# Reordering of the tensor, scalar and vector engine work inside one GRU segment of the two-group pipelined GNN kernel

A Trainium2 kernel in raw Bass, reviewed for correctness before it was run.

## The reference

~~~python
import numpy as np
import jax
import jax.numpy as jnp
def _softmax(x, axis=-1):
    return jax.nn.softmax(x, axis=axis)
def _gelu(x):
    return jax.nn.gelu(x, approximate=True)
def _silu(x):
    return jax.nn.silu(x)
def _sigmoid(x):
    return jax.nn.sigmoid(x)
def _layernorm(x, axis=-1, eps=1e-05):
    m = jnp.mean(x, axis=axis, keepdims=True)
    v = jnp.var(x, axis=axis, keepdims=True)
    return (x - m) / jnp.sqrt(v + eps)
def _scatter_add(tgt, idx, src, axis=0):
    return tgt.at[idx].add(src)
def _segment_sum(src, seg, n):
    return jax.ops.segment_sum(src, seg, n)
kernel_name = 'mk_adj_preln_d1_adj_r2_3c8eb3'
def setup_inputs(seed: int=0):
    np.random.seed(seed)
    _w = jnp.asarray
    def _rec_inputs():
        import jax
        import jax.numpy as jnp
        _gk = jax.random.key(seed)
        x = 7.22e-05 + 1 * jax.random.normal(jax.random.fold_in(_gk, 1), (32, 256, 256), jnp.float32)
        _a = jax.random.bernoulli(jax.random.fold_in(_gk, 2), 0.015625, (256, 256))
        _a = jnp.logical_or(_a, jnp.swapaxes(_a, -1, -2))
        _a = jnp.logical_or(_a, jnp.eye(256, dtype=bool))
        _af = _a.astype(jnp.float32)
        _af = _af * jax.random.uniform(jax.random.fold_in(_gk, 3), (256, 256), jnp.float32, 0.05, 0.00390622)
        adj = _af
        return (x, adj)
    x, adj = _rec_inputs()
    def _L0_gnn_setup():
        import jax, jax.numpy as jnp
        import numpy as np
        B, N, D, T = (64, 128, 256, 3)
        def _lin(v, W, b):
            return jnp.einsum('...i,oi->...o', v, W) + b
        key = jax.random.key(seed)
        ks = jax.random.split(key, 12)
        s2 = 1.0 / np.sqrt(2 * D)
        s1 = 1.0 / np.sqrt(D)
        return {'x': jax.random.normal(ks[0], (B, N, D), jnp.float32), 'in_mat': jax.random.uniform(ks[1], (N, N), jnp.float32) / N, 'out_mat': jax.random.uniform(ks[2], (N, N), jnp.float32) / N, 'w3_w': jax.random.normal(ks[3], (D, 2 * D), jnp.float32) * s2, 'w3_b': jnp.zeros((D,), jnp.float32), 'u3_w': jax.random.normal(ks[4], (D, D), jnp.float32) * s1, 'u3_b': jnp.zeros((D,), jnp.float32), 'w4_w': jax.random.normal(ks[5], (D, 2 * D), jnp.float32) * s2, 'w4_b': jnp.zeros((D,), jnp.float32), 'w5_w': jax.random.normal(ks[6], (D, 2 * D), jnp.float32) * s2, 'w5_b': jnp.zeros((D,), jnp.float32), 'u5_w': jax.random.normal(ks[7], (D, D), jnp.float32) * s1, 'u5_b': jnp.zeros((D,), jnp.float32)}
    _L0_gnn_all = _L0_gnn_setup()
    _L0_gnn_in = {k: v for k, v in _L0_gnn_all.items() if k in ('w3_w', 'w3_b', 'u3_w', 'u3_b', 'w4_w', 'w4_b', 'w5_w', 'w5_b', 'u5_w', 'u5_b')}
    del _L0_gnn_all
    return {'x': x, 'adj': adj, 'L0_gnn_w3_w': _L0_gnn_in['w3_w'], 'L0_gnn_w3_b': _L0_gnn_in['w3_b'], 'L0_gnn_u3_w': _L0_gnn_in['u3_w'], 'L0_gnn_u3_b': _L0_gnn_in['u3_b'], 'L0_gnn_w4_w': _L0_gnn_in['w4_w'], 'L0_gnn_w4_b': _L0_gnn_in['w4_b'], 'L0_gnn_w5_w': _L0_gnn_in['w5_w'], 'L0_gnn_w5_b': _L0_gnn_in['w5_b'], 'L0_gnn_u5_w': _L0_gnn_in['u5_w'], 'L0_gnn_u5_b': _L0_gnn_in['u5_b']}
def reference(x, adj, L0_gnn_w3_w, L0_gnn_w3_b, L0_gnn_u3_w, L0_gnn_u3_b, L0_gnn_w4_w, L0_gnn_w4_b, L0_gnn_w5_w, L0_gnn_w5_b, L0_gnn_u5_w, L0_gnn_u5_b):
    import jax
    import jax.numpy as jnp
    def _L0_gnn_ref(x, in_mat, out_mat, w3_w, w3_b, u3_w, u3_b, w4_w, w4_b, w5_w, w5_b, u5_w, u5_b):
        import jax, jax.numpy as jnp
        import numpy as np
        B, N, D, T = (64, 128, 256, 3)
        def _lin(v, W, b):
            return jnp.einsum('...i,oi->...o', v, W) + b
        h = x
        for _ in range(T):
            a_in = jnp.einsum('nm,bmd->bnd', in_mat, h)
            a_out = jnp.einsum('nm,bmd->bnd', out_mat, h)
            av = jnp.concatenate([a_in, a_out], axis=-1)
            z = jax.nn.sigmoid(_lin(av, w3_w, w3_b) + _lin(h, u3_w, u3_b))
            r = jax.nn.sigmoid(_lin(av, w4_w, w4_b) + _lin(h, u3_w, u3_b))
            hv = jnp.tanh(_lin(av, w5_w, w5_b) + _lin(r * h, u5_w, u5_b))
            h = (1.0 - z) * h + z * hv
        return h
    h = jnp.maximum(_layernorm(x, axis=-1), 0.0)
    x = x + _L0_gnn_ref(h, adj, adj, L0_gnn_w3_w, L0_gnn_w3_b, L0_gnn_u3_w, L0_gnn_u3_b, L0_gnn_w4_w, L0_gnn_w4_b, L0_gnn_w5_w, L0_gnn_w5_b, L0_gnn_u5_w, L0_gnn_u5_b)
    return x
_drawn_inputs = setup_inputs
def setup_inputs(seed=0):
    import zlib
    import numpy as np
    out = dict(_drawn_inputs(seed))
    spreads = {'L0_gnn_w3_b': (0.0, 0.586),
     'L0_gnn_u3_b': (0.0, 0.511),
     'L0_gnn_w4_b': (0.0, 0.8),
     'L0_gnn_w5_b': (0.0, 0.1),
     'L0_gnn_u5_b': (0.0, 0.1)}
    factors = {'L0_gnn_w4_w': 6.146}
    for name, (base, spread) in spreads.items():
        noise = np.random.default_rng([zlib.crc32(name.encode()), seed]).standard_normal(out[name].shape)
        drawn = base * np.exp(spread * noise) if base else spread * noise
        out[name] = jnp.asarray(drawn.astype(out[name].dtype))
    for name, factor in factors.items():
        out[name] = (out[name] * factor).astype(out[name].dtype)
    return out
~~~

## The kernel before

This version passed the check below.

~~~python
from contextlib import ExitStack
import concourse.bass as bass
from concourse import mybir
F32 = mybir.dt.float32
F32R = mybir.dt.float32r
ALU = mybir.AluOpType
ACT = mybir.ActivationFunctionType
P = 128
EPS = 1e-5
ADJ, U3, W4, W5, W34, U5 = range(6)
def gnn_kernel(nc, x, adj, w3_w, w3_b, u3_w, u3_b, w4_w, w4_b, w5_w, w5_b, u5_w, u5_b, out):
    NBATCH, N, D = x.shape
    STEPS = 3
    GB = 512 // N
    ROWS = GB * N
    KC = D // P
    NCH = N // P
    RB = GB * NCH
    GROUPS = NBATCH // GB
    PAIRS = GROUPS // 2
    SEGS = 2 * STEPS
    LAST = PAIRS * SEGS - 1
    BK = 32
    BP = P // BK
    assert D == 256 and N == 256 and GROUPS % 2 == 0
    x_rows = x.rearrange("(g b) (p c) d -> g p b (c d)", b=GB, c=NCH)
    out_rows = out.rearrange("(g b) (p c) d -> g p b (c d)", b=GB, c=NCH)
    with ExitStack() as ctx:
        def sb(name, shape, dt=F32):
            return ctx.enter_context(nc.sbuf_tensor(name, shape, dt))
        def psum(name, shape):
            return ctx.enter_context(nc.psum_tensor(name, shape, F32))
        def sem(name):
            return ctx.enter_context(nc.semaphore(name))
        ident = sb("ident", [P, P])
        neg_half = sb("neg_half", [P, RB])
        warm = sb("warm", [P, 1])
        w_nat = {k: sb(f"{k}_nat", [P, KC, 2 * D]) for k in ("w3", "w4", "w5")}
        u_nat = {k: sb(f"{k}_nat", [P, KC, D]) for k in ("u3", "u5")}
        adj_nat = sb("adj_nat", [P, NCH, N])
        w_sum = {k: sb(f"{k}_sum", [P, KC, D]) for k in ("w3", "w4", "w5")}
        w_diff = sb("w_diff", [P, KC, D])
        mat_hi = sb("mat_hi", [P, 6, KC, D], F32R)
        mat_lo = sb("mat_lo", [P, 6, KC, D], F32R)
        bias_rows = sb("bias_rows", [5 * KC, P])
        bias_cols = sb("bias_cols", [P, 5 * KC])
        bias_z = sb("bias_z", [P, KC])
        bias_r = sb("bias_r", [P, KC])
        bias_h = sb("bias_h", [P, KC])
        x_in = [sb(f"x_in{q}", [P, RB, D]) for q in range(2)]
        x_keep = [sb(f"x_keep{q}", [P, RB, D]) for q in range(2)]
        normed = [sb(f"normed{q}", [P, RB, D]) for q in range(2)]
        nat_hi = [sb(f"nat_hi{q}", [P, RB, D], F32R) for q in range(2)]
        nat_lo = [sb(f"nat_lo{q}", [P, RB, D], F32R) for q in range(2)]
        hT = [sb(f"hT{q}", [P, KC, ROWS]) for q in range(2)]
        hT_hi = [sb(f"hT_hi{q}", [P, KC, ROWS], F32R) for q in range(2)]
        hT_lo = [sb(f"hT_lo{q}", [P, KC, ROWS], F32R) for q in range(2)]
        y_out = [sb(f"y_out{q}", [P, RB, D]) for q in range(2)]
        a_hi = sb("a_hi", [P, KC, ROWS], F32R)
        a_lo = sb("a_lo", [P, KC, ROWS], F32R)
        r = sb("r", [P, KC, ROWS])
        rh = sb("rh", [P, KC, ROWS])
        rh_hi = sb("rh_hi", [P, KC, ROWS], F32R)
        rh_lo = sb("rh_lo", [P, KC, ROWS], F32R)
        z = sb("z", [P, KC, ROWS])
        hv = sb("hv", [P, KC, ROWS])
        delta = sb("delta", [P, KC, ROWS])
        blocks = sb("blocks", [P, BP, KC, RB, BK])
        moved = sb("moved", [P, BP, KC, RB, BK])
        bounce = nc.dram_tensor("bounce", [P, BP, KC * RB * BK], F32, kind="Internal").ap()
        stats = sb("stats", [P, RB, 6])
        mean2 = sb("mean2", [P, RB])
        mdiff = sb("mdiff", [P, RB])
        msq = sb("msq", [P, RB])
        m2sum = sb("m2sum", [P, RB])
        mean = sb("mean", [P, RB])
        var = sb("var", [P, RB])
        rstd = sb("rstd", [P, RB])
        ps_a = psum("ps_a", [P, KC, ROWS])
        ps_r = psum("ps_r", [P, KC, ROWS])
        ps_h = psum("ps_h", [P, KC, ROWS])
        ps_t = psum("ps_t", [P, 2, ROWS])
        loaded = {k: sem(f"{k}_loaded") for k in ("adj", "u3", "w4", "w5", "w3", "u5")}
        b_loaded = sem("b_loaded")
        x_loaded = [sem("x_loaded_a"), sem("x_loaded_b")]
        y_free = [sem("y_free_a"), sem("y_free_b")]
        ident_zero = sem("ident_zero")
        ident_ready = sem("ident_ready")
        w_summed = sem("w_summed")
        mat_turned = sem("mat_turned")
        mat_hi_ready = sem("mat_hi_ready")
        mat_ready = sem("mat_ready")
        bias_turned = sem("bias_turned")
        bias_copied = sem("bias_copied")
        bias_ready = sem("bias_ready")
        tables_in = sem("tables_in")
        agg_done = sem("agg_done")
        r_pre_done = sem("r_pre_done")
        z_pre_done = sem("z_pre_done")
        hv_pre_done = sem("hv_pre_done")
        a_hi_ready = sem("a_hi_ready")
        a_split = sem("a_split")
        r_ready = sem("r_ready")
        z_ready = sem("z_ready")
        hv_ready = sem("hv_ready")
        rh_ready = sem("rh_ready")
        rh_hi_ready = sem("rh_hi_ready")
        rh_split = sem("rh_split")
        delta_ready = sem("delta_ready")
        zdelta_ready = sem("zdelta_ready")
        hT_new = sem("hT_new")
        hT_hi_ready = sem("hT_hi_ready")
        hT_split = sem("hT_split")
        nat_hi_ready = sem("nat_hi_ready")
        nat_split = sem("nat_split")
        blocks_ready = sem("blocks_ready")
        bounced = sem("bounced")
        moved_in = sem("moved_in")
        turned = sem("turned")
        turn_taken = sem("turn_taken")
        stat_step = sem("stat_step")
        rstd_ready = sem("rstd_ready")
        normed_ready = sem("normed_ready")
        y_ready = sem("y_ready")
        x_kept = [sem("x_kept_a"), sem("x_kept_b")]
        def seg(pair, j):
            return pair * SEGS + j
        def new_group(pair, j):
            return 2 * pair + (1 if j == 0 else 2)
        STAT_STEPS = 6
        def triple(pe, dst, st_hi, st_lo, mv_hi, mv_lo, first, last):
            pe.matmul(dst, st_hi, mv_hi, start=first, stop=False, skip_group_check=True)
            pe.matmul(dst, st_hi, mv_lo, start=False, stop=False, skip_group_check=True)
            return pe.matmul(dst, st_lo, mv_hi, start=False, stop=last, skip_group_check=True)
        def product(pe, dst, mat, o, mv_hi, mv_lo, k, first, last):
            cols = slice(o * P, (o + 1) * P)
            return triple(pe, dst[:, o, :], mat_hi[:, mat, k, cols], mat_lo[:, mat, k, cols],
                          mv_hi[:, k, :], mv_lo[:, k, :], first, last)
        def mat_bank(i):
            return (ps_r, ps_h, ps_t)[i // 2][:, i % 2, :].rearrange("p (k o) -> p k o", k=KC)
        def moved_chunk(k):
            return moved[:, :, k].rearrange("p q b f -> p b q f")
        def chunk(t, k):
            return t[:, :, k * P:(k + 1) * P].rearrange("p b (q f) -> p b q f", f=BK)
        def bits(t):
            return t.bitcast(F32)
        block = ctx.enter_context(nc.Block())
        @block.sync
        def _(sp):
            def batches(t):
                return t[:].rearrange("p (b c) d -> p b (c d)", b=GB)
            for q in range(2):
                sp.sem_inc(y_free[q], 16)
            sp.dma_start(batches(x_in[0]), x_rows[0]).then_inc(x_loaded[0], 16)
            sp.dma_start(adj_nat[:], adj.rearrange("(p c) m -> p c m", c=NCH)).then_inc(loaded["adj"], 16)
            for k, w, t in (("u3", u3_w, u_nat["u3"]), ("w4", w4_w, w_nat["w4"]), ("w5", w5_w, w_nat["w5"]),
                            ("w3", w3_w, w_nat["w3"]), ("u5", u5_w, u_nat["u5"])):
                sp.dma_start(t[:], w.rearrange("(c p) d -> p c d", p=P)).then_inc(loaded[k], 16)
            sp.dma_start(batches(x_in[1]), x_rows[1]).then_inc(x_loaded[1], 16)
            def load_next(pair, q):
                sp.wait_ge(x_kept[q], pair + 1)
                sp.dma_start(batches(x_in[q]), x_rows[2 * (pair + 1) + q]).then_inc(x_loaded[q], 16)
            def store(pair, q):
                sp.wait_ge(y_ready, 2 * pair + q + 1)
                sp.dma_start(out_rows[2 * pair + q], batches(y_out[q])).then_inc(y_free[q], 16)
            def move_blocks(s):
                for k in range(KC):
                    sp.wait_ge(blocks_ready, 2 * s + k + 1)
                    sp.dma_start(bounce[:, :, k * RB * BK:(k + 1) * RB * BK],
                                 blocks[:, :, k].rearrange("p w b f -> p w (b f)")).then_inc(bounced, 16)
                sp.wait_ge(bounced, 16 * KC * (s + 1))
                for w in range(BP):
                    sp.dma_start(moved[w * BK:(w + 1) * BK].rearrange("i q k b f -> i q (k b f)"),
                                 bounce.rearrange("(q i) w e -> w i q e", i=BK)[w]).then_inc(moved_in, 16)
            def segment(pair, j, more=True):
                s, q = seg(pair, j), j % 2
                move_blocks(s - 1)
                if j in (2, 3) and more:
                    load_next(pair, q)
                if j == SEGS - 1:
                    store(pair, 0)
                if j == 0:
                    store(pair - 1, 1)
            with sp.Fori(0, PAIRS - 1) as pair:
                for j in range(1, SEGS):
                    segment(pair, j)
                segment(pair + 1, 0)
            for j in range(1, SEGS):
                segment(PAIRS - 1, j, more=False)
            for b in range(GB):
                sp.wait_ge(y_ready, GROUPS + b)
                sp.dma_start(out_rows[GROUPS - 1][:, b], batches(y_out[1])[:, b]).then_inc(y_free[1], 16)
            sp.wait_ge(y_free[0], 16 * (PAIRS + 1))
            sp.wait_ge(y_free[1], 16 * (PAIRS + GB))
        @block.gpsimd
        def _(pool):
            nc.gpsimd.memset(ident[:], 0.0).then_inc(ident_zero, 1)
            pool.wait_ge(ident_zero, 1)
            nc.gpsimd.affine_select(out=ident[:], in_=ident[:], compare_op=ALU.not_equal, fill=1.0, base=0,
                                    pattern=[[-1, P]], channel_multiplier=1).then_inc(ident_ready, 1)
            nc.gpsimd.memset(neg_half[:], -0.5).then_inc(ident_ready, 1)
            pool.wait_ge(ident_ready, 2)
            with pool.Fori(0, GROUPS) as group:
                pool.wait_ge(stat_step, group * STAT_STEPS + STAT_STEPS)
                nc.gpsimd.tensor_tensor(rstd[:], var[:], neg_half[:], ALU.pow).then_inc(rstd_ready, 1)
        @block.tensor
        def _(pe):
            def turn_matrix(i, rows):
                for k in range(KC):
                    for o in range(KC):
                        t = pe.transpose(mat_bank(i)[:, k, o * P:(o + 1) * P], rows(o, k), ident[:])
                t.then_inc(mat_turned, 1)
            def turn_new(group, q):
                pe.wait_ge(normed_ready, group + 1)
                for k in range(KC):
                    for b in range(RB):
                        t = pe.transpose(ps_t[:, k, b * P:(b + 1) * P], normed[q][:, b, k * P:(k + 1) * P], ident[:])
                    t.then_inc(turned, 1)
            def turn_last():
                pe.wait_ge(turn_taken, 2 * GROUPS)
                pe.wait_ge(hT_new, 2 * LAST + 2)
                for b in range(RB):
                    for k in range(KC):
                        at = (b % 2) * D + k * P
                        t = pe.transpose(ps_t[:, b // 2, at:at + P], hT[1][:, k, b * P:(b + 1) * P], ident[:])
                    if b % 2 == 1:
                        t.then_inc(turned, 1)
            def segment(pair, j, tail=True, new=False):
                s, q = seg(pair, j), j % 2
                start = not tail
                if tail:
                    pe.wait_ge(a_split, 2 * s)
                else:
                    pe.wait_ge(mat_ready, ADJ + 1)
                    pe.wait_ge(bias_copied, 1)
                for c in range(KC):
                    pe.wait_ge(nat_split, 2 * s + c + 1)
                    cols = slice(c * P, (c + 1) * P)
                    for b in range(GB):
                        for m in range(NCH):
                            mm = triple(pe, ps_a[:, c, b * N:(b + 1) * N],
                                        nat_hi[q][:, b * NCH + m, cols], nat_lo[q][:, b * NCH + m, cols],
                                        mat_hi[:, ADJ, m, :], mat_lo[:, ADJ, m, :], m == 0, m == NCH - 1)
                    mm.then_inc(agg_done, 1)
                if start:
                    pe.wait_ge(w_summed, 2)
                    turn_matrix(W5, lambda o, k: w_sum["w5"][:, o, k * P:(k + 1) * P])
                    pe.wait_ge(mat_ready, U3 + 1)
                pe.wait_ge(hT_split, 2 * s + 2)
                if tail:
                    pe.wait_ge(z_ready, 2 * s)
                for o in range(KC):
                    for k in range(KC):
                        product(pe, ps_r, U3, o, hT_hi[q], hT_lo[q], k, k == 0, False)
                if start:
                    pe.wait_ge(mat_ready, W4 + 1)
                for o in range(KC):
                    for k in range(KC):
                        if o == 0:
                            pe.wait_ge(a_split, 2 * s + k + 1)
                        mm = product(pe, ps_r, W4, o, a_hi, a_lo, k, False, k == KC - 1)
                    mm.then_inc(r_pre_done, 1)
                if tail:
                    pe.wait_ge(hv_ready, 2 * s)
                else:
                    pe.wait_ge(turn_taken, 2)
                    pe.wait_ge(w_summed, 4)
                    turn_matrix(W34, lambda o, k: w_diff[:, o, k * P:(k + 1) * P])
                    pe.wait_ge(loaded["u5"], 16)
                    turn_matrix(U5, lambda o, k: u_nat["u5"][:, o, k * P:(k + 1) * P])
                    pe.wait_ge(mat_ready, W5 + 1)
                for o in range(KC):
                    for k in range(KC):
                        product(pe, ps_h, W5, o, a_hi, a_lo, k, k == 0, False)
                if start:
                    pe.wait_ge(mat_ready, W34 + 1)
                for o in range(KC):
                    pe.wait_ge(r_ready, 2 * s + o + 1)
                    for k in range(KC):
                        mm = product(pe, ps_r, W34, o, a_hi, a_lo, k, False, k == KC - 1)
                    mm.then_inc(z_pre_done, 1)
                if start:
                    pe.wait_ge(mat_ready, U5 + 1)
                if new:
                    group = new_group(pair, j)
                    pe.wait_ge(turn_taken, 2 * group)
                    turn_new(group, 1 - q)
                for o in range(KC):
                    for k in range(KC):
                        if o == 0:
                            pe.wait_ge(rh_split, 2 * s + k + 1)
                        mm = product(pe, ps_h, U5, o, rh_hi, rh_lo, k, False, k == KC - 1)
                    mm.then_inc(hv_pre_done, 1)
            pe.wait_ge(ident_ready, 1)
            pe.wait_ge(b_loaded, 5 * 16)
            pe.transpose(ps_a[:, 0, 0:5 * KC], bias_rows[:], ident[0:5 * KC, 0:5 * KC]).then_inc(bias_turned, 1)
            pe.wait_ge(loaded["adj"], 16)
            turn_matrix(ADJ, lambda o, k: adj_nat[:, o, k:N:NCH])
            pe.wait_ge(loaded["u3"], 16)
            turn_matrix(U3, lambda o, k: u_nat["u3"][:, o, k * P:(k + 1) * P])
            turn_new(0, 0)
            pe.wait_ge(w_summed, 1)
            turn_matrix(W4, lambda o, k: w_sum["w4"][:, o, k * P:(k + 1) * P])
            segment(0, 0, tail=False, new=True)
            with pe.Fori(0, PAIRS - 1) as pair:
                for j in range(1, SEGS):
                    segment(pair, j, new=j == SEGS - 1)
                segment(pair + 1, 0, new=True)
            for j in range(1, SEGS):
                segment(PAIRS - 1, j)
            turn_last()
        @block.scalar
        def _(act):
            def split_new(group, q):
                act.wait_ge(normed_ready, group + 1)
                nc.scalar.activation(nat_hi[q][:], normed[q][:], ACT.Relu).then_inc(nat_hi_ready, 2)
            def take_new(q, group):
                for k in range(KC):
                    act.wait_ge(turned, 2 * group + k + 1)
                    nc.scalar.activation(hT_hi[q][:, k, :], ps_t[:, k, :], ACT.Relu).then_inc(hT_hi_ready, 1)
                    nc.scalar.activation(hT[q][:, k, :], ps_t[:, k, :], ACT.Relu).then_inc(turn_taken, 1)
            def split_matrix(i):
                act.wait_ge(mat_turned, i + 1)
                nc.scalar.activation(mat_hi[:, i], mat_bank(i), ACT.Copy).then_inc(mat_hi_ready, 1)
            def keep_x(pair, q, s):
                act.wait_ge(zdelta_ready, 2 * (s - 1))
                act.wait_ge(normed_ready, 2 * pair + q + 1)
                act.wait_ge(x_loaded[q], 16 * (pair + 1))
                nc.scalar.activation(x_keep[q][:], x_in[q][:], ACT.Copy).then_inc(x_kept[q], 1)
            def segment(pair, j, tail=True, new=False, more=True):
                s, q = seg(pair, j), j % 2
                last_step = j in (0, SEGS - 1)
                if j in (2, 3):
                    keep_x(pair, q, s)
                for c in range(KC):
                    act.wait_ge(agg_done, 2 * s + c + 1)
                    nc.scalar.activation(a_hi[:, c, :], ps_a[:, c, :], ACT.Copy).then_inc(a_hi_ready, 1)
                if not tail:
                    split_matrix(W5)
                if tail and not last_step:
                    act.wait_ge(hT_new, 2 * s)
                    nc.scalar.activation(hT_hi[1 - q][:], hT[1 - q][:], ACT.Copy).then_inc(hT_hi_ready, 2)
                if tail:
                    act.wait_ge(rh_ready, 2 * s)
                for o in range(KC):
                    act.wait_ge(r_pre_done, 2 * s + o + 1)
                    nc.scalar.activation(r[:, o, :], ps_r[:, o, :], ACT.Sigmoid,
                                         bias=bias_r[:, o:o + 1]).then_inc(r_ready, 1)
                if not tail:
                    split_matrix(W34)
                    split_matrix(U5)
                for c in range(KC):
                    act.wait_ge(rh_ready, 2 * s + c + 1)
                    nc.scalar.activation(rh_hi[:, c, :], rh[:, c, :], ACT.Copy).then_inc(rh_hi_ready, 1)
                if tail and not last_step:
                    act.wait_ge(moved_in, 16 * BP * s)
                    for k in range(KC):
                        nc.scalar.activation(chunk(nat_hi[1 - q], k), moved_chunk(k),
                                             ACT.Copy).then_inc(nat_hi_ready, 1)
                if not tail:
                    split_new(1, 1)
                if j >= SEGS - 2 and more:
                    split_new(2 * (pair + 1) + q, q)
                if tail:
                    act.wait_ge(zdelta_ready, 2 * s)
                for o in range(KC):
                    act.wait_ge(z_pre_done, 2 * s + o + 1)
                    nc.scalar.activation(z[:, o, :], ps_r[:, o, :], ACT.Sigmoid,
                                         bias=bias_z[:, o:o + 1]).then_inc(z_ready, 1)
                if new:
                    if tail:
                        act.wait_ge(blocks_ready, 2 * s)
                    take_new(1 - q, new_group(pair, j))
                for o in range(KC):
                    act.wait_ge(hv_pre_done, 2 * s + o + 1)
                    nc.scalar.activation(hv[:, o, :], ps_h[:, o, :], ACT.Tanh,
                                         bias=bias_h[:, o:o + 1]).then_inc(hv_ready, 1)
            for i, b in enumerate((w3_b, u3_b, w4_b, w5_b, u5_b)):
                act.dma_start(bias_rows[i * KC:(i + 1) * KC, :], b.rearrange("(c p) -> c p", p=P)).then_inc(b_loaded, 16)
            act.wait_ge(ident_ready, 2)
            nc.scalar.activation(warm[:], neg_half[:, 0:1], ACT.Sigmoid).then_inc(tables_in, 1)
            split_matrix(ADJ)
            split_matrix(U3)
            split_new(0, 0)
            take_new(0, 0)
            split_matrix(W4)
            act.wait_ge(bias_ready, 3)
            segment(0, 0, tail=False, new=True)
            with act.Fori(0, PAIRS - 1) as pair:
                for j in range(1, SEGS):
                    segment(pair, j, new=j == SEGS - 1)
                segment(pair + 1, 0, new=True)
            for j in range(1, SEGS):
                segment(PAIRS - 1, j, more=False)
        @block.vector
        def _(dve):
            def measure(group, pair, q):
                step = lambda n: group * STAT_STEPS + n
                dve.wait_ge(x_loaded[q], 16 * (pair + 1))
                for b in range(RB):
                    last = nc.vector.bn_stats(stats[:, b, :], x_in[q][:, b, :])
                last.then_inc(stat_step, 1)
                dve.wait_ge(stat_step, step(1))
                nc.vector.tensor_tensor(mean2[:], stats[:, :, 1], stats[:, :, 4], ALU.add)
                nc.vector.tensor_tensor(mdiff[:], stats[:, :, 1], stats[:, :, 4], ALU.subtract)
                nc.vector.tensor_tensor(m2sum[:], stats[:, :, 2], stats[:, :, 5], ALU.add).then_inc(stat_step, 1)
                dve.wait_ge(stat_step, step(2))
                nc.vector.tensor_tensor(msq[:], mdiff[:], mdiff[:], ALU.mult).then_inc(stat_step, 1)
                nc.vector.tensor_scalar(mean[:], mean2[:], 0.5, None, ALU.mult).then_inc(stat_step, 1)
                dve.wait_ge(stat_step, step(4))
                nc.vector.tensor_scalar(msq[:], msq[:], 0.25, EPS, ALU.mult, ALU.add).then_inc(stat_step, 1)
                dve.wait_ge(stat_step, step(5))
                nc.vector.scalar_tensor_tensor(out=var[:], in0=m2sum[:], scalar=1.0 / D, in1=msq[:],
                                               op0=ALU.mult, op1=ALU.add).then_inc(stat_step, 1)
            def normalise(group, q):
                dve.wait_ge(rstd_ready, group + 1)
                for b in range(RB):
                    last = nc.vector.tensor_scalar(normed[q][:, b, :], x_in[q][:, b, :], mean[:, b:b + 1],
                                                   rstd[:, b:b + 1], ALU.subtract, ALU.mult)
                last.then_inc(normed_ready, 1)
            def split_new(group, q, s):
                dve.wait_ge(normed_ready, group + 1)
                dve.wait_ge(nat_hi_ready, 2 * s + 2)
                nc.vector.scalar_tensor_tensor(out=nat_lo[q][:], in0=normed[q][:], scalar=0.0, in1=bits(nat_hi[q][:]),
                                               op0=ALU.max, op1=ALU.subtract).then_inc(nat_split, 2)
            def split_matrix(i):
                dve.wait_ge(mat_hi_ready, i + 1)
                nc.vector.tensor_tensor(mat_lo[:, i], mat_bank(i), bits(mat_hi[:, i]),
                                        ALU.subtract).then_inc(mat_ready, 1)
            def take_new(q, s, group):
                for k in range(KC):
                    dve.wait_ge(hT_hi_ready, 2 * s + k + 1)
                    dve.wait_ge(turn_taken, 2 * group + k + 1)
                    nc.vector.tensor_tensor(hT_lo[q][:, k, :], hT[q][:, k, :], bits(hT_hi[q][:, k, :]),
                                            ALU.subtract).then_inc(hT_split, 1)
            def make_delta(s, q, c):
                dve.wait_ge(hv_ready, 2 * s + c + 1)
                nc.vector.tensor_tensor(delta[:, c, :], hv[:, c, :], hT[q][:, c, :],
                                        ALU.subtract).then_inc(delta_ready, 1)
            def make_zdelta(s, c):
                dve.wait_ge(delta_ready, 2 * s + c + 1)
                nc.vector.tensor_tensor(delta[:, c, :], z[:, c, :], delta[:, c, :],
                                        ALU.mult).then_inc(zdelta_ready, 1)
            def make_state(s, q, c):
                dve.wait_ge(zdelta_ready, 2 * s + c + 1)
                nc.vector.tensor_tensor(hT[q][:, c, :], hT[q][:, c, :], delta[:, c, :],
                                        ALU.add).then_inc(hT_new, 1)
            def split_a(s, c):
                dve.wait_ge(a_hi_ready, 2 * s + c + 1)
                nc.vector.tensor_tensor(a_lo[:, c, :], ps_a[:, c, :], bits(a_hi[:, c, :]),
                                        ALU.subtract).then_inc(a_split, 1)
            def split_state(s, q):
                dve.wait_ge(hT_hi_ready, 2 * s + 2)
                nc.vector.tensor_tensor(hT_lo[q][:], hT[q][:], bits(hT_hi[q][:]), ALU.subtract).then_inc(hT_split, 2)
            def make_blocks(s, q, k):
                dve.wait_ge(hT_new, 2 * s + k + 1)
                nc.vector.transpose(blocks[:, :, k].rearrange("p w b f -> p b w f"),
                                    hT[q][:, k, :].rearrange("p (b w i) -> p b w i", b=RB,
                                                             i=BK)).then_inc(blocks_ready, 1)
            def take_state(s, q):
                dve.wait_ge(moved_in, 16 * BP * (s - 1))
                for k in range(KC):
                    dve.wait_ge(nat_hi_ready, 2 * s + k + 1)
                    nc.vector.tensor_tensor(chunk(nat_lo[q], k), moved_chunk(k), chunk(bits(nat_hi[q][:]), k),
                                            ALU.subtract).then_inc(nat_split, 1)
            def add_x(pair, q, s):
                dve.wait_ge(y_free[q], 16 * (pair + 1))
                dve.wait_ge(moved_in, 16 * BP * (s + 1))
                for k in range(KC):
                    last = nc.vector.tensor_tensor(chunk(y_out[q], k), moved_chunk(k), chunk(x_keep[q], k), ALU.add)
                last.then_inc(y_ready, 1)
            def add_x_last():
                dve.wait_ge(y_free[1], 16 * PAIRS)
                for b in range(GB):
                    dve.wait_ge(turned, 2 * GROUPS + b + 1)
                    nc.vector.tensor_tensor(y_out[1][:, NCH * b:NCH * (b + 1), :],
                                            ps_t[:, b, :].rearrange("p (c d) -> p c d", d=D),
                                            x_keep[1][:, NCH * b:NCH * (b + 1), :], ALU.add).then_inc(y_ready, 1)
            def segment(pair, j, tail=True, new=False, more=True):
                s, q = seg(pair, j), j % 2
                last_step = j in (0, SEGS - 1)
                if tail:
                    make_delta(s - 1, 1 - q, 0)
                    make_zdelta(s - 1, 0)
                    make_state(s - 1, 1 - q, 0)
                    split_a(s, 0)
                    make_delta(s - 1, 1 - q, 1)
                    make_blocks(s - 1, 1 - q, 0)
                    split_a(s, 1)
                    make_zdelta(s - 1, 1)
                    make_state(s - 1, 1 - q, 1)
                    make_blocks(s - 1, 1 - q, 1)
                else:
                    for c in range(KC):
                        split_a(s, c)
                    split_matrix(W5)
                    measure(1, 0, 1)
                    normalise(1, 1)
                if tail and not last_step:
                    split_state(s + 1, 1 - q)
                for c in range(KC):
                    dve.wait_ge(r_ready, 2 * s + c + 1)
                    nc.vector.tensor_tensor(rh[:, c, :], r[:, c, :], hT[q][:, c, :], ALU.mult).then_inc(rh_ready, 1)
                if not tail:
                    split_matrix(W34)
                    split_matrix(U5)
                for c in range(KC):
                    dve.wait_ge(rh_hi_ready, 2 * s + c + 1)
                    nc.vector.tensor_tensor(rh_lo[:, c, :], rh[:, c, :], bits(rh_hi[:, c, :]),
                                            ALU.subtract).then_inc(rh_split, 1)
                if not tail:
                    split_new(1, 1, 1)
                if j in (3, 4) and more:
                    measure(2 * (pair + 1) + 1 - q, pair + 1, 1 - q)
                    normalise(2 * (pair + 1) + 1 - q, 1 - q)
                if tail and not last_step:
                    take_state(s + 1, 1 - q)
                elif tail:
                    add_x(pair if j else pair - 1, 1 - q, s - 1)
                if j >= SEGS - 2 and more:
                    split_new(2 * (pair + 1) + q, q, seg(pair + 1, q))
                if new:
                    take_new(1 - q, s + 1, new_group(pair, j))
            def sum_halves(k):
                dve.wait_ge(loaded[k], 16)
                nc.vector.tensor_tensor(w_sum[k][:], w_nat[k][:, :, 0:D], w_nat[k][:, :, D:2 * D],
                                        ALU.add).then_inc(w_summed, 1)
            measure(0, 0, 0)
            dve.wait_ge(bias_turned, 1)
            nc.vector.tensor_copy(bias_cols[:], ps_a[:, 0, 0:5 * KC]).then_inc(bias_copied, 1)
            dve.wait_ge(bias_copied, 1)
            b_w3, b_u3, b_w4, b_w5, b_u5 = (bias_cols[:, i * KC:(i + 1) * KC] for i in range(5))
            nc.vector.tensor_tensor(bias_z[:], b_w3, b_u3, ALU.add).then_inc(bias_ready, 1)
            nc.vector.tensor_tensor(bias_r[:], b_w4, b_u3, ALU.add).then_inc(bias_ready, 1)
            nc.vector.tensor_tensor(bias_h[:], b_w5, b_u5, ALU.add).then_inc(bias_ready, 1)
            normalise(0, 0)
            split_matrix(ADJ)
            split_matrix(U3)
            sum_halves("w4")
            split_new(0, 0, 0)
            sum_halves("w5")
            take_new(0, 0, 0)
            sum_halves("w3")
            split_matrix(W4)
            dve.wait_ge(w_summed, 3)
            nc.vector.tensor_tensor(w_diff[:], w_sum["w3"][:], w_sum["w4"][:], ALU.subtract).then_inc(w_summed, 1)
            segment(0, 0, tail=False, new=True)
            with dve.Fori(0, PAIRS - 1) as pair:
                for j in range(1, SEGS):
                    segment(pair, j, new=j == SEGS - 1)
                segment(pair + 1, 0, new=True)
            for j in range(1, SEGS):
                segment(PAIRS - 1, j, more=False)
            for c in range(KC):
                make_delta(LAST, 1, c)
                make_zdelta(LAST, c)
                make_state(LAST, 1, c)
            add_x_last()
_INS = ["x", "adj", "L0_gnn_w3_w", "L0_gnn_w3_b", "L0_gnn_u3_w", "L0_gnn_u3_b", "L0_gnn_w4_w", "L0_gnn_w4_b",
        "L0_gnn_w5_w", "L0_gnn_w5_b", "L0_gnn_u5_w", "L0_gnn_u5_b"]
def kernel(**inputs):
    import numpy as _np
    import concourse.bacc as _bacc
    from concourse import mybir as _mybir
    from concourse.bass_utils import run_bass_kernel_spmd as _run
    nc = _bacc.Bacc("TRN2", target_bir_lowering=False, num_devices=1)
    arrays, args = {}, []
    for name in _INS:
        a = _np.ascontiguousarray(inputs[name])
        arrays[f"in_{name}"] = a
        args.append(nc.dram_tensor(f"in_{name}", a.shape, _mybir.dt.from_np(a.dtype), kind="ExternalInput").ap())
    x = inputs["x"]
    args.append(nc.dram_tensor("out_x", x.shape, _mybir.dt.from_np(_np.dtype("float32")), kind="ExternalOutput").ap())
    gnn_kernel(nc, *args)
    r = _run(nc, [arrays], core_ids=[0])
    return r.results[0]["out_x"]
~~~

## The change

The change shortens the stalls at a segment boundary. The tensor engine starts the U3 gate products as soon as each half of the previous z has left its PSUM bank, and runs the adjacency aggregation inside them. W4 walks k outermost, so its first half needs only the first half of the aggregate.
The vector engine overlaps the two halves of the state update and sends the new state to the block transposes before it splits the aggregate. The split of the next pair's normalised input moves earlier on the scalar and vector engines, ahead of the work that waits for the DMA bounce.

~~~diff
--- before.py
+++ after.py
@@ -224,16 +224,14 @@
                         at = (b % 2) * D + k * P
                         t = pe.transpose(ps_t[:, b // 2, at:at + P], hT[1][:, k, b * P:(b + 1) * P], ident[:])
                     if b % 2 == 1:
                         t.then_inc(turned, 1)
-            def segment(pair, j, tail=True, new=False):
-                s, q = seg(pair, j), j % 2
-                start = not tail
-                if tail:
-                    pe.wait_ge(a_split, 2 * s)
-                else:
+            def aggregate(s, q, start):
+                if start:
                     pe.wait_ge(mat_ready, ADJ + 1)
                     pe.wait_ge(bias_copied, 1)
+                else:
+                    pe.wait_ge(a_split, 2 * s)
                 for c in range(KC):
                     pe.wait_ge(nat_split, 2 * s + c + 1)
                     cols = slice(c * P, (c + 1) * P)
                     for b in range(GB):
@@ -241,26 +239,32 @@
                             mm = triple(pe, ps_a[:, c, b * N:(b + 1) * N],
                                         nat_hi[q][:, b * NCH + m, cols], nat_lo[q][:, b * NCH + m, cols],
                                         mat_hi[:, ADJ, m, :], mat_lo[:, ADJ, m, :], m == 0, m == NCH - 1)
                     mm.then_inc(agg_done, 1)
+            def segment(pair, j, tail=True, new=False):
+                s, q = seg(pair, j), j % 2
+                start = not tail
                 if start:
+                    aggregate(s, q, start)
                     pe.wait_ge(w_summed, 2)
                     turn_matrix(W5, lambda o, k: w_sum["w5"][:, o, k * P:(k + 1) * P])
                     pe.wait_ge(mat_ready, U3 + 1)
                 pe.wait_ge(hT_split, 2 * s + 2)
-                if tail:
-                    pe.wait_ge(z_ready, 2 * s)
-                for o in range(KC):
+                for o in range(KC):
+                    if tail:
+                        pe.wait_ge(z_ready, 2 * (s - 1) + o + 1)
                     for k in range(KC):
+                        if tail and (o, k) == (1,1):
+                            aggregate(s, q, start)
                         product(pe, ps_r, U3, o, hT_hi[q], hT_lo[q], k, k == 0, False)
                 if start:
                     pe.wait_ge(mat_ready, W4 + 1)
-                for o in range(KC):
-                    for k in range(KC):
-                        if o == 0:
-                            pe.wait_ge(a_split, 2 * s + k + 1)
+                for k in range(KC):
+                    pe.wait_ge(a_split, 2 * s + k + 1)
+                    for o in range(KC):
                         mm = product(pe, ps_r, W4, o, a_hi, a_lo, k, False, k == KC - 1)
-                    mm.then_inc(r_pre_done, 1)
+                        if k == KC - 1:
+                            mm.then_inc(r_pre_done, 1)
                 if tail:
                     pe.wait_ge(hv_ready, 2 * s)
                 else:
                     pe.wait_ge(turn_taken, 2)
@@ -351,17 +355,17 @@
                     split_matrix(U5)
                 for c in range(KC):
                     act.wait_ge(rh_ready, 2 * s + c + 1)
                     nc.scalar.activation(rh_hi[:, c, :], rh[:, c, :], ACT.Copy).then_inc(rh_hi_ready, 1)
+                if j >= SEGS - 2 and more:
+                    split_new(2 * (pair + 1) + q, q)
                 if tail and not last_step:
                     act.wait_ge(moved_in, 16 * BP * s)
                     for k in range(KC):
                         nc.scalar.activation(chunk(nat_hi[1 - q], k), moved_chunk(k),
                                              ACT.Copy).then_inc(nat_hi_ready, 1)
                 if not tail:
                     split_new(1, 1)
-                if j >= SEGS - 2 and more:
-                    split_new(2 * (pair + 1) + q, q)
                 if tail:
                     act.wait_ge(zdelta_ready, 2 * s)
                 for o in range(KC):
                     act.wait_ge(z_pre_done, 2 * s + o + 1)
@@ -481,16 +485,16 @@
                 last_step = j in (0, SEGS - 1)
                 if tail:
                     make_delta(s - 1, 1 - q, 0)
                     make_zdelta(s - 1, 0)
+                    make_delta(s - 1, 1 - q, 1)
                     make_state(s - 1, 1 - q, 0)
-                    split_a(s, 0)
-                    make_delta(s - 1, 1 - q, 1)
+                    make_zdelta(s - 1, 1)
                     make_blocks(s - 1, 1 - q, 0)
-                    split_a(s, 1)
-                    make_zdelta(s - 1, 1)
                     make_state(s - 1, 1 - q, 1)
                     make_blocks(s - 1, 1 - q, 1)
+                    split_a(s, 0)
+                    split_a(s, 1)
                 else:
                     for c in range(KC):
                         split_a(s, c)
                     split_matrix(W5)
@@ -511,15 +515,16 @@
                 if not tail:
                     split_new(1, 1, 1)
                 if j in (3, 4) and more:
                     measure(2 * (pair + 1) + 1 - q, pair + 1, 1 - q)
+                if j >= SEGS - 2 and more:
+                    split_new(2 * (pair + 1) + q, q, seg(pair + 1, q))
+                if j in (3, 4) and more:
                     normalise(2 * (pair + 1) + 1 - q, 1 - q)
                 if tail and not last_step:
                     take_state(s + 1, 1 - q)
                 elif tail:
                     add_x(pair if j else pair - 1, 1 - q, s - 1)
-                if j >= SEGS - 2 and more:
-                    split_new(2 * (pair + 1) + q, q, seg(pair + 1, q))
                 if new:
                     take_new(1 - q, s + 1, new_group(pair, j))
             def sum_halves(k):
                 dve.wait_ge(loaded[k], 16)
~~~

## The check

The check is the build for the chip, then a run in the instruction-level simulator with its race detector on. The run must end, and the outputs must be finite and agree with the reference within bounds. The ways it can end:

A. it passes
B. a data race: two accesses to the same memory (SBUF, PSUM or DRAM) that nothing orders, a PSUM bank conflict among them
C. a semaphore race: a wait that different increments can meet, or an increment or clear that is not ordered with a wait and can change what the wait sees
D. deadlock or hang: instructions wait on each other for ever, whether the build finds the cycle, the simulator stops, or the run times out
E. NaN or inf turns up in an output or on the way
F. wrong values: finite, but they differ from the reference by more than the check allows
G. a read of memory that was never written or still holds another tile's data, or an access out of bounds
H. the build refuses the kernel: no space, an operand or instruction that the hardware rules do not allow, or a check of the builder such as low-precision accumulation
I. the chip stops the program with an error

## The review, before the run

Sizes: GB=2, KC=2, RB=4, GROUPS=16, PAIRS=8, SEGS=6. The counting semaphores move by two per segment, and their waits assume that increments arrive in segment order.

**PE order, ps_r.** U3 half `o` waits `z_ready >= 2 * (s - 1) + o + 1`, so the z read of that bank is over. The other half is another bank. Safe.

**PE order, ps_a.** `aggregate` waits `a_split >= 2 * s`, so both readers of segment s-1 are done. Interleaving it in U3 touches other banks, so `start` clears no foreign written-bits. a_hi and a_lo are rewritten only after `agg_done` of s, behind the last PE reads of s-1. Safe.

**W4 with k outermost.** `r_pre_done` still rises twice, for o=0 then o=1, each after the last accumulation into its bank. Safe.

**Deadlock.** The earlier `hT_split >= 2 * s + 2` wait is met from segment s-1, by `split_state` or `take_new`. Neither needs the aggregate of s. The vector tail before `split_a(s, 0)` needs only hv and z of s-1. No cycle.

**State update.** delta, zdelta, state and blocks keep their waits per half. z and hv are overwritten only after `zdelta_ready >= 2 * s`. The `blocks` and `moved` reuse chain is unchanged.

**Earlier split_new, j=4.** Here both a `split_new` and a state split run, so the swap matters. Take pair 0, s=4, q=0.

- ACT: `nat_hi_ready` enters at 10. `split_new(2, 0)` raises it to 12 for nat_hi[0], which belongs to segment 6. The two copies from `moved` raise it to 13 and 14 for nat_hi[1], which belongs to segment 5.
- DVE: `split_new(2, 0, 6)` waits `nat_hi_ready >= 2*6+2 = 14`, so it waits for all four increments. `take_state(5, 1)` then finds 11 and 12 already met, after the real copies. nat_hi is safe, and nothing hangs.
- DVE: `nat_split` enters at 10: 2 from the preamble and 2 from each of segments 0 to 3. `split_new` now comes first, and its `.then_inc(nat_split, 2)` makes it 12. Then come `normalise` and `take_state(5, 1)`, which writes nat_lo[1] and raises it to 13 and 14.
- PE, segment 5, q=1: `pe.wait_ge(nat_split, 2 * s + c + 1)` asks for 11 and 12. Both are met by the split of nat_lo[0]. PE then reads `nat_lo[q]`, which is nat_lo[1].

Before the change `take_state` supplied 11 and 12, and `split_new` supplied 13 and 14.

**Can another wait order that read?** Before the segment-5 aggregate PE waits for:
- `hT_split >= 12`, from `split_state(5, 1)` early in DVE segment 4;
- `z_ready` 9 and 10, from ACT, whose only link to DVE here is `zdelta_ready >= 8` and other points before `take_state`;
- `a_split >= 10`, from `split_a(4, 1)`, also earlier.

`hv_ready` of segment 4 is waited on only later, before W5, and would not help either. So the `take_state(5, 1)` writes of nat_lo[1] and the PE weight reads of it have no order. This occurs in the first trip of the Fori loop and in every later one. Delaying the aggregate behind three U3 products changes timing only.

It is not a semaphore race: DVE alone increments `nat_split`, in a fixed order, and the wait is met deterministically by the wrong producer. If values alone were judged, stale nat_lo would cost only the low-order correction.

**j=5.** `split_new` moves ahead of `add_x`, which touches no nat counter. Safe.

**Build, shapes, uninitialised reads.** No new tile or operand form. nat_lo[1] was written for earlier segments, so a premature read is stale rather than unwritten.

Least trust: the `nat_split` order on the vector engine at j=4.

A 6%, B 84%, C 4%, D 2%, E 0.5%, F 2%, G 0.5%, H 0.5%, I 0.5%.
Forecast: B.

## The result

The version failed with a data race.

~~~text
RaceCondition: Single-core race (core 0)
READ(nat_lo1) without proper synchronization with prior op WRITE(nat_lo1) which is DVE instruction #154, but this READ is only synchronized with DVE instructions through #149.
Prior Instruction I-2487 : DVE TensorTensor wait:S[nat_hi_ready]>=R[DVE_tmp_2484] out=[dt.float32r@nat_lo1_set:[[1024, 128], [256, 4], [1, 128]]] in=[dt.float32@moved_set:[[1024, 128], [32, 4], [256, 4], [1, 32]], dt.float32@nat_hi1_set:[[1024, 128], [256, 4], [1, 128]]] op=AluOpType.subtract  update:S[nat_split]++1
Current Instruction I-910 :  PE Matmult out=[dt.float32@ps_a_set:[[1024, 128], [1, 256]]] in=[dt.float32r@mat_hi_set:[[3072, 128], [1, 256]], dt.float32r@nat_lo1_set:[[1024, 128], [1, 128]]] start_tensor_calc=False stop_tensor_calc=False tile_size=(128, 128) tile_position=(0, 0) 
~~~

## The repair

A later version passed the same check. Against the failing version:

~~~diff
--- before.py
+++ after.py
@@ -111,9 +111,9 @@
         hT_new = sem("hT_new")
         hT_hi_ready = sem("hT_hi_ready")
         hT_split = sem("hT_split")
+        blocks_ready = sem("blocks_ready")
         nat_hi_ready = sem("nat_hi_ready")
         nat_split = sem("nat_split")
-        blocks_ready = sem("blocks_ready")
         bounced = sem("bounced")
         moved_in = sem("moved_in")
         turned = sem("turned")
@@ -121,10 +121,14 @@
         stat_step = sem("stat_step")
         rstd_ready = sem("rstd_ready")
         normed_ready = sem("normed_ready")
+        new_nat_hi_ready = sem("new_nat_hi_ready")
+        new_nat_split = sem("new_nat_split")
         y_ready = sem("y_ready")
         x_kept = [sem("x_kept_a"), sem("x_kept_b")]
         def seg(pair, j):
             return pair * SEGS + j
+        def moved_before(pair, j):
+            return pair * (SEGS - 2) + j - 2
         def new_group(pair, j):
             return 2 * pair + (1 if j == 0 else 2)
         STAT_STEPS = 6
@@ -225,14 +229,18 @@
                         t = pe.transpose(ps_t[:, b // 2, at:at + P], hT[1][:, k, b * P:(b + 1) * P], ident[:])
                     if b % 2 == 1:
                         t.then_inc(turned, 1)
-            def aggregate(s, q, start):
+            def aggregate(pair, j, start):
+                s, q = seg(pair, j), j % 2
                 if start:
                     pe.wait_ge(mat_ready, ADJ + 1)
                     pe.wait_ge(bias_copied, 1)
                 else:
                     pe.wait_ge(a_split, 2 * s)
+                if j < 2:
+                    pe.wait_ge(new_nat_split, 2 * pair + q + 1)
                 for c in range(KC):
-                    pe.wait_ge(nat_split, 2 * s + c + 1)
+                    if j >= 2:
+                        pe.wait_ge(nat_split, 2 * moved_before(pair, j) + c + 1)
                     cols = slice(c * P, (c + 1) * P)
                     for b in range(GB):
                         for m in range(NCH):
@@ -244,7 +252,7 @@
                 s, q = seg(pair, j), j % 2
                 start = not tail
                 if start:
-                    aggregate(s, q, start)
+                    aggregate(pair, j, start)
                     pe.wait_ge(w_summed, 2)
                     turn_matrix(W5, lambda o, k: w_sum["w5"][:, o, k * P:(k + 1) * P])
                     pe.wait_ge(mat_ready, U3 + 1)
@@ -254,7 +262,7 @@
                         pe.wait_ge(z_ready, 2 * (s - 1) + o + 1)
                     for k in range(KC):
                         if tail and (o, k) == (1,1):
-                            aggregate(s, q, start)
+                            aggregate(pair, j, start)
                         product(pe, ps_r, U3, o, hT_hi[q], hT_lo[q], k, k == 0, False)
                 if start:
                     pe.wait_ge(mat_ready, W4 + 1)
@@ -317,7 +325,7 @@
         def _(act):
             def split_new(group, q):
                 act.wait_ge(normed_ready, group + 1)
-                nc.scalar.activation(nat_hi[q][:], normed[q][:], ACT.Relu).then_inc(nat_hi_ready, 2)
+                nc.scalar.activation(nat_hi[q][:], normed[q][:], ACT.Relu).then_inc(new_nat_hi_ready, 1)
             def take_new(q, group):
                 for k in range(KC):
                     act.wait_ge(turned, 2 * group + k + 1)
@@ -422,11 +430,11 @@
                     last = nc.vector.tensor_scalar(normed[q][:, b, :], x_in[q][:, b, :], mean[:, b:b + 1],
                                                    rstd[:, b:b + 1], ALU.subtract, ALU.mult)
                 last.then_inc(normed_ready, 1)
-            def split_new(group, q, s):
+            def split_new(group, q):
                 dve.wait_ge(normed_ready, group + 1)
-                dve.wait_ge(nat_hi_ready, 2 * s + 2)
+                dve.wait_ge(new_nat_hi_ready, group + 1)
                 nc.vector.scalar_tensor_tensor(out=nat_lo[q][:], in0=normed[q][:], scalar=0.0, in1=bits(nat_hi[q][:]),
-                                               op0=ALU.max, op1=ALU.subtract).then_inc(nat_split, 2)
+                                               op0=ALU.max, op1=ALU.subtract).then_inc(new_nat_split, 1)
             def split_matrix(i):
                 dve.wait_ge(mat_hi_ready, i + 1)
                 nc.vector.tensor_tensor(mat_lo[:, i], mat_bank(i), bits(mat_hi[:, i]),
@@ -461,10 +469,10 @@
                 nc.vector.transpose(blocks[:, :, k].rearrange("p w b f -> p b w f"),
                                     hT[q][:, k, :].rearrange("p (b w i) -> p b w i", b=RB,
                                                              i=BK)).then_inc(blocks_ready, 1)
-            def take_state(s, q):
-                dve.wait_ge(moved_in, 16 * BP * (s - 1))
-                for k in range(KC):
-                    dve.wait_ge(nat_hi_ready, 2 * s + k + 1)
+            def take_state(s, q, n):
+                dve.wait_ge(moved_in, 16 * BP * (s + 1))
+                for k in range(KC):
+                    dve.wait_ge(nat_hi_ready, 2 * n + k + 1)
                     nc.vector.tensor_tensor(chunk(nat_lo[q], k), moved_chunk(k), chunk(bits(nat_hi[q][:]), k),
                                             ALU.subtract).then_inc(nat_split, 1)
             def add_x(pair, q, s):
@@ -513,15 +521,15 @@
                     nc.vector.tensor_tensor(rh_lo[:, c, :], rh[:, c, :], bits(rh_hi[:, c, :]),
                                             ALU.subtract).then_inc(rh_split, 1)
                 if not tail:
-                    split_new(1, 1, 1)
+                    split_new(1, 1)
                 if j in (3, 4) and more:
                     measure(2 * (pair + 1) + 1 - q, pair + 1, 1 - q)
                 if j >= SEGS - 2 and more:
-                    split_new(2 * (pair + 1) + q, q, seg(pair + 1, q))
+                    split_new(2 * (pair + 1) + q, q)
                 if j in (3, 4) and more:
                     normalise(2 * (pair + 1) + 1 - q, 1 - q)
                 if tail and not last_step:
-                    take_state(s + 1, 1 - q)
+                    take_state(s - 1, 1 - q, moved_before(pair, j + 1))
                 elif tail:
                     add_x(pair if j else pair - 1, 1 - q, s - 1)
                 if new:
@@ -542,7 +550,7 @@
             split_matrix(ADJ)
             split_matrix(U3)
             sum_halves("w4")
-            split_new(0, 0, 0)
+            split_new(0, 0)
             sum_halves("w5")
             take_new(0, 0, 0)
             sum_halves("w3")
~~~

## Which parts matter

Each of these was run through the same check:

- only the part of the repair at lines 114 to 124 (from `nat_hi_ready = sem("nat_hi_ready")`) of the failing version: failed with a data race, as before
- only the part of the repair at lines 128 to 228 (from `def new_group(pair, j):`) of the failing version: deadlocked ("DeadlockException: Deadlock detected! / simulate(): machine quiescent with 8 timeline(s) still parked — deadlock: /   core 0 I-1765: parked on SemWait { wait: SyncWait { sync_type: semaphore, id: 121, ant_name: Some("agg_done"), wait_mode: sem_ge_reg, wait_value: None, wait_reg: Some("Activation_tmp_1762") }, receive_overhead_ns: 8 }")
- the repair without its part at lines 234 to 257 (from `for c in range(KC):`) of the failing version: deadlocked ("DeadlockException: Deadlock detected! / simulate(): machine quiescent with 65 timeline(s) still parked — deadlock: /   core 0 I-1718: parked on SemWait { wait: SyncWait { sync_type: semaphore, id: 121, ant_name: Some("agg_done"), wait_mode: sem_ge_imm, wait_value: Some(1), wait_reg: None }, receive_overhead_ns: 8 }")

## Why

**The fault.** `nat_split` is one running count that stands for writes of both `nat_lo[0]` and `nat_lo[1]`. The change moved `split_new` ahead of `take_state` on the vector engine, and that swaps the owners of four counts at j=4.

First trip, pair 0, s=4, q=0:
- `nat_split` enters at 10: 2 from the preamble's `split_new(0, 0, 0)` and 2 from each of segments 0 to 3.
- `split_new(2, 0, 6)` writes `nat_lo[0]` for segment 6 and does `.then_inc(nat_split, 2)`, giving 12.
- Four `normalise` instructions follow.
- `take_state(5, 1)` then writes the two chunks of `nat_lo[1]`, giving 13 and 14.
- PE in segment 5 (q=1) does `pe.wait_ge(nat_split, 2 * s + c + 1)`, which asks for 11 and 12. `split_new` has already met both, and PE reads `nat_lo[1]`.

The tool's numbers fit. Compute instructions in the vector block, waits left out, come to 29 in the preamble, 27 in segment 0, 17 each in segments 1 and 2, and 32 in segment 3, total 122. Segment 4 adds 15 up to `rh_lo` and 11 in `measure`, total 148. So #149 is `split_new(2, 0, 6)`, #150 to #153 are `normalise`, and #154 is the first chunk of `take_state(5, 1)`. "Only synchronized with DVE instructions through #149" is the wait being met by the wrong producer.

`nat_hi[1]` does not race. `split_new` waits `nat_hi_ready` for 2*6+2 = 14, which comes after both ScalarE copies from `moved`.

**The repair.** `split_new` gets its own counters, `new_nat_hi_ready` and `new_nat_split`. PE waits `new_nat_split` at `2 * pair + q + 1` for j < 2. For j >= 2 it waits `nat_split` at `2 * moved_before(pair, j) + c + 1`. For pair 0, j=5 that is 7 and 8. `take_state` runs in segments 1 to 4, two increments each, so segment 4's calls supply exactly 7 and 8. `take_state`'s `nat_hi_ready` wait is renumbered the same way. This cures the fault, because the PE read now follows the write of its own buffer; the new order stays.

**What has no part in it.**
- The moved `blocks_ready` line.
- The first argument of `take_state`: 16 * BP * s before and after.
- The U3/aggregate interleave, the W4 loop and the state-update order, which the passing version keeps.

**The partial runs.**
- The part at lines 114 to 124 declares semaphores that nothing uses. The race stays.
- The part at lines 128 to 228, by the diff's line numbers, changes `aggregate`'s signature but not its calls. Segment 1 then passes s=1, q=1 as pair and j, so `seg` gives 7. On PE, `pe.wait_ge(a_split, 2 * s)` asks for 14 and stands before `mm.then_inc(agg_done, 1)`. ScalarE's `agg_done` wait stands before the `a_hi` copy, on which `split_a` depends. `a_split` stays at 2, so PE waits for DVE, DVE for ACT and ACT for PE. This is a mismatch of halves and says nothing about the race.
- Without lines 234 to 257, `split_new` no longer raises `nat_split`, but PE still waits `nat_split` for 1 in segment 0, before its `agg_done` increment. The first increment now comes from `take_state` in segment 1, later in vector code. ACT parks on `agg_done` at 1, as printed. Producers and waits have to move together.

**Not settled.** No run undoes only the reordering. A smaller repair would move `split_new` back on both engines (not run). Moving it back on the vector engine alone would let `take_state`'s waits for 11 and 12 be met by ScalarE's earlier `split_new`, exposing `nat_hi[1]` (not run). The message does not say what value the simulated read saw.

## On a chip

It can do harm: the Trainium skill's architecture page says that engines run in parallel and are ordered only by semaphores, so PE may load the old `nat_lo[1]` beside the new `nat_hi[1]` and add a stale low-order correction. By the code, segment 4's U5 products and three U3 products precede that read on PE, so the write may still come first; no timing of it is shown.

## The review in hindsight

The review was right on the letter, the buffer and the place. The deciding step was to number each count with its producer: "`split_new` now comes first, and its `.then_inc(nat_split, 2)` makes it 12", set against PE's 11 and 12 and the different buffer `nat_lo[1]`. The tool's #149 and #154 are those very instructions.

Two more steps held up. It went through the other waits before the segment-5 aggregate (`hT_split`, `z_ready`, `a_split`) and found none that follows `take_state`. It also separated `nat_hi`, covered by the wait for 14, from `nat_lo`, and the message puts the race on `nat_lo1`.

The choice of B over C rested on `nat_split` having a single incrementing engine with a fixed order, and the tool agreed. The orders of work it called safe are kept in the passing version.

## What to carry to other kernels

When two operations that increment the same counting semaphore change places, write down for every wait value which instruction now supplies it and which buffer that instruction wrote. A count can stay right in total, with no deadlock, while the wait is met by the write of another buffer. If two streams of writes are to change order against each other, a semaphore for each keeps their counts apart; move its producers and waits together, and still check every reuse of the buffers. Moving the producers without PE's waits deadlocked here.
